# A change to a kernel

A Trainium2 kernel in Tile for eight cores. Each change is traced through the code before it is run; then its result is given, and at the end why.

## The inputs

From the reference program:

~~~python
kernel_name = 'mk_adaln_d1_jaxref_r4_e1bc7a'
_drawn_inputs = setup_float32
def setup_float32(seed: int=0):
    np.random.seed(seed)
    _w = jnp.asarray
    def _L0_attn_setup():
        import jax, jax.numpy as jnp
        import numpy as np
        B, S, HID = (4, 256, 256)
        H, D = (16, 64)
        NEG_INF = -10000000000.0
        def rope_alternate(inputs, position, min_timescale=1.0, max_timescale=10000.0):
            d = inputs.shape[-1]
            half = d // 2
            fraction = 2.0 * jnp.arange(half, dtype=jnp.float32) / d
            timescale = min_timescale * (max_timescale / min_timescale) ** fraction
            sinusoid = position[:, :, None, None] / timescale
            sin, cos = (jnp.sin(sinusoid), jnp.cos(sinusoid))
            first, second = jnp.split(inputs, 2, axis=-1)
            return jnp.concatenate([(first * cos - second * sin).astype(inputs.dtype), (second * cos + first * sin).astype(inputs.dtype)], axis=-1)
        key = jax.random.key(0)
        k1, k2, k3 = jax.random.split(key, 3)
        x = jax.random.normal(k1, (B, S, HID), dtype=jnp.float32)
        wqkv = jax.random.normal(k2, (HID, 3 * H * D), dtype=jnp.float32) * (1.0 / np.sqrt(HID))
        wo = jax.random.normal(k3, (H * D, HID), dtype=jnp.float32) * (1.0 / np.sqrt(H * D))
        return {'x': x, 'wqkv': wqkv, 'wo': wo}
    _L0_attn_in = _L0_attn_setup()
    def _L0_ffn_setup():
        import jax, jax.numpy as jnp
        import numpy as np
        NUM_EXPERTS = 8
        HIDDEN = 256
        FFN = 1024
        BATCH = 2
        SEQ = 512
        key = jax.random.key(0)
        k_x, k_g, k_u, k_d = jax.random.split(key, 4)
        scale_in = 1.0 / np.sqrt(HIDDEN)
        scale_mid = 1.0 / np.sqrt(FFN)
        return {'hidden_states': jax.random.normal(k_x, (BATCH, SEQ, HIDDEN), dtype=jnp.float32), 'Wg': jax.random.normal(k_g, (NUM_EXPERTS, HIDDEN, FFN), dtype=jnp.float32) * scale_in, 'Wu': jax.random.normal(k_u, (NUM_EXPERTS, HIDDEN, FFN), dtype=jnp.float32) * scale_in, 'Wd': jax.random.normal(k_d, (NUM_EXPERTS, FFN, HIDDEN), dtype=jnp.float32) * scale_mid}
    _L0_ffn_in = _L0_ffn_setup()
    _L0_c = _w((lambda *s: np.random.randn(*s).astype(np.float32) * 0.05)(8, 256))
    _L0_wmod = _w((lambda *s: np.random.randn(*s).astype(np.float32) * 0.05)(256, 6 * 256) * 256 ** (-0.5))
    _d = {'L0_attn_x': _L0_attn_in['x'], 'L0_attn_wqkv': _L0_attn_in['wqkv'], 'L0_attn_wo': _L0_attn_in['wo'], 'L0_ffn_Wg': _L0_ffn_in['Wg'], 'L0_ffn_Wu': _L0_ffn_in['Wu'], 'L0_ffn_Wd': _L0_ffn_in['Wd'], 'L0_c': _L0_c, 'L0_wmod': _L0_wmod}
    _x0 = _d['L0_attn_x']
    _d['L0_attn_x'] = jax.random.normal(jax.random.fold_in(jax.random.key(0), 1), (8, 512, 256), dtype=_x0.dtype)
    del _x0
    return _d
def setup_float32(seed=0):
    import zlib
    import numpy as np
    out = dict(_drawn_inputs(seed))
    spreads = {}
    factors = {}
    for name, (base, spread) in spreads.items():
        noise = np.random.default_rng([zlib.crc32(name.encode()), seed]).standard_normal(out[name].shape)
        drawn = base * np.exp(spread * noise) if base else spread * noise
        out[name] = jnp.asarray(drawn.astype(out[name].dtype))
    for name, factor in factors.items():
        out[name] = (out[name] * factor).astype(out[name].dtype)
    return out
def setup_inputs():
    return {k: jnp.asarray(v).astype(jnp.bfloat16) for k, v in setup_float32(0).items()}
~~~

## The kernel

This version passes the check below.

~~~python
import contextlib
import numpy as np
import ml_dtypes
import concourse.bass as bass
import concourse.tile as tile
from concourse import mybir
BF16 = mybir.dt.bfloat16
F32 = mybir.dt.float32
ALU = mybir.AluOpType
ACTF = mybir.ActivationFunctionType
P = 128
S = 512
NB = 4
HID = 256
KC = 2
H = 16
D = 64
FQ = H * D
E = 8
FFN = 1024
FT = FFN // P
EPS = 1e-5
def input_shard_spec():
    b = ("core_a", "core_b", "hbm")
    return {"L0_attn_x": (b, None, None), "L0_c": (b, None)}
def _rope_tables():
    half = D // 2
    fraction = 2.0 * np.arange(half, dtype=np.float64) / D
    timescale = 10000.0**fraction
    ang = np.arange(S, dtype=np.float64)[None, :] / timescale[:, None]
    cos, sin = np.cos(ang), np.sin(ang)
    ct = np.concatenate([cos] * 4, axis=0)
    st = np.concatenate([sin] * 4, axis=0)
    t = np.stack([ct, st, -st], axis=1).reshape(P, 3, 2, S // 2)
    return np.ascontiguousarray(t.transpose(0, 2, 1, 3)).reshape(P, 3 * S).astype(ml_dtypes.bfloat16)
class DstSplit:
    def __init__(self, halves):
        self.halves = halves
    def __getitem__(self, key):
        p, k, cols = key
        n = S // 2
        a = cols.start // n
        return self.halves[a][p, k, cols.start - a * n : cols.stop - a * n]
def kernel(tc, ins, outs):
    nc = tc.nc
    x_d, wqkv_d, wo_d = ins["L0_attn_x"], ins["L0_attn_wqkv"], ins["L0_attn_wo"]
    wg_d, wu_d, wd_d = ins["L0_ffn_Wg"], ins["L0_ffn_Wu"], ins["L0_ffn_Wd"]
    c_d, wmod_d = ins["L0_c"], ins["L0_wmod"]
    out = outs[0]
    rope_d = nc.inline_tensor(_rope_tables(), name="rope_tables")
    with contextlib.ExitStack() as stack:
        stack.enter_context(tc.manual_schedule())
        cp = stack.enter_context(tc.sbuf_pool(name="const", bufs=1))
        ps = stack.enter_context(tc.psum_pool(name="ps", bufs=1))
        def bank(tag, shape, dtype, bufs=1):
            return ps.tile(shape, dtype, name=tag, tag=tag, bufs=bufs)
        x_sb = cp.tile([P, NB, HID], BF16, name="x_sb")
        c_sb = cp.tile([P, KC], BF16, name="c_sb")
        wmod_sb = cp.tile([P, KC, 6 * HID], BF16, name="wmod_sb", tag="W6")
        wqkv_sb = cp.tile([P, KC, 3 * FQ], BF16, name="wqkv_sb", tag="W12")
        rope_sb = cp.tile([P, 2, 3, S // 2], BF16, name="rope_sb")
        wo_sb = cp.tile([P, FT, HID], BF16, name="wo_sb")
        def load_x(eng, hb):
            eng.dma_start(out=x_sb[:, 2 * hb : 2 * hb + 2], in_=x_d[0, hb * 256 : (hb + 1) * 256].rearrange("(i p) d -> p i d", p=P))
        def load_wmod(eng, lo, hi):
            eng.dma_start(out=wmod_sb[:, :, lo:hi], in_=wmod_d[:, lo:hi].rearrange("(k p) f -> p k f", p=P))
        def load_wqkv(eng, lo, hi):
            eng.dma_start(out=wqkv_sb[:, :, lo:hi], in_=wqkv_d[:, lo:hi].rearrange("(k p) f -> p k f", p=P))
        def load_rope(a):
            nc.sync.dma_start(out=rope_sb[:, a], in_=rope_d[:, a * 3 * S // 2 : (a + 1) * 3 * S // 2].rearrange("p (t s) -> p t s", t=3))
        load_x(nc.sync, 0)
        nc.scalar.dma_start(out=c_sb[:], in_=c_d[0].rearrange("(k p) -> p k", p=P))
        load_wmod(nc.sync, 0, 512)
        load_wqkv(nc.sync, FQ, FQ + S)
        load_wqkv(nc.sync, 0, S)
        load_rope(0)
        load_wqkv(nc.sync, FQ + S, 2 * FQ)
        load_wqkv(nc.sync, S, FQ)
        load_x(nc.sync, 1)
        load_wqkv(nc.sync, 2 * FQ, 3 * FQ)
        load_wmod(nc.sync, 512, 1536)
        load_rope(1)
        nc.sync.dma_start(out=wo_sb[:], in_=wo_d.rearrange("(k p) f -> p k f", p=P))
        wg_sb = [cp.tile([P, KC, FFN], BF16, name=f"wg{e}") for e in range(E)]
        wu_sb = [cp.tile([P, KC, FFN], BF16, name=f"wu{e}") for e in range(E)]
        wd_sb = [cp.tile([P, FT, HID], BF16, name=f"wd{e}") for e in range(E)]
        def load_expert(e, what):
            dst, src = ((wg_sb, wg_d), (wu_sb, wu_d), (wd_sb, wd_d))[what]
            nc.sync.dma_start(out=dst[e][:], in_=src[e].rearrange("(k p) f -> p k f", p=P))
        for what in range(3):
            load_expert(0, what)
        wsrc = cp.tile([P, S], BF16, name="wsrc", tag="M1")
        keep = lambda n=1: warm_up(n, None)
        nc.vector.memset(wsrc[:], 0.0)
        ident = cp.tile([P, P], BF16, name="ident")
        nc.gpsimd.memset(ident[:], 0.0)
        nc.gpsimd.affine_select(out=ident[:], in_=ident[:], compare_op=ALU.not_equal, fill=1.0, base=0, pattern=[[-1, P]], channel_multiplier=1)
        mask = cp.tile([P, S], BF16, name="mask")
        nc.gpsimd.memset(mask[:], 0.0)
        nc.gpsimd.affine_select(out=mask[:, S - P : S], in_=mask[:, S - P : S], compare_op=ALU.is_ge, fill=-8e10, base=0, pattern=[[-1, P]], channel_multiplier=1)
        mhalf = cp.tile([P, NB], F32, name="mhalf")
        nc.gpsimd.memset(mhalf[:], -0.5)
        wk = stack.enter_context(tc.sbuf_pool(name="work", bufs=2))
        st = cp.tile([P, NB, 6], F32, name="st")
        mv = cp.tile([P, 2, NB, 2], F32, name="mv")
        rs = cp.tile([P, 2, NB], F32, name="rs")
        def layer_norm_T(src, blocks, dstT, which):
            layer_norm_stats(src, blocks, which)
            layer_norm_apply(src, blocks, dstT, which)
        def layer_norm_stats(src, blocks, which):
            b0, b1 = blocks[0], blocks[-1] + 1
            for b in blocks:
                sb = wk.tile([P, 6], F32, name="bst", tag="bst")
                nc.vector.bn_stats(sb[:], src[:, b, :])
                nc.vector.bn_aggr(mv[:, which, b, :], sb[:])
            nc.vector.tensor_scalar(rs[:, which, b0:b1], in0=mv[:, which, b0:b1, 1], scalar1=EPS, scalar2=None, op0=ALU.add)
            nc.gpsimd.tensor_tensor(rs[:, which, b0:b1], in0=rs[:, which, b0:b1], in1=mhalf[:, b0:b1], op=ALU.pow)
        def layer_norm_x(src, b, which, tag="mx"):
            xn = wk.tile([P, HID], BF16, name="xn")
            nc.vector.tensor_scalar(xn[:], in0=src[:, b, :], scalar1=mv[:, which, b, 0:1], scalar2=rs[:, which, b : b + 1], op0=ALU.subtract, op1=ALU.mult)
            tp = bank(tag, [P, KC, P], BF16, 2 if tag in "gu" else 1)
            for k in range(KC):
                nc.tensor.transpose(tp[:, k, :], xn[:, k * P : (k + 1) * P], ident[:])
            return tp
        def layer_norm_affine(tp, b, dstT, which, on_dve=False):
            for k in range(KC):
                if on_dve:
                    nc.vector.tensor_scalar(dstT[:, k, b * P : (b + 1) * P], in0=tp[:, k, :], scalar1=modT[which][:, 2 + k : 3 + k], scalar2=modT[which][:, k : k + 1], op0=ALU.mult, op1=ALU.add)
                    continue
                nc.scalar.activation(dstT[:, k, b * P : (b + 1) * P], tp[:, k, :], ACTF.Identity, scale=modT[which][:, 2 + k : 3 + k], bias=modT[which][:, k : k + 1])
        def layer_norm_apply(src, blocks, dstT, which, tag="mx"):
            for b in blocks:
                layer_norm_affine(layer_norm_x(src, b, which, tag), b, dstT, which)
        HS = S // 2
        qT = [cp.tile([P, H // 4, 2, HS], BF16, name=f"qT{a}") for a in range(2)]
        kT = [cp.tile([P, H // 4, 2, HS], BF16, name=f"kT{a}") for a in range(2)]
        v_sb = [cp.tile([P, H, D + 1], BF16, name=f"v{b}", tag=f"v{b}") for b in range(NB)]
        for b in range(NB):
            nc.gpsimd.memset(v_sb[b][:, :, D : D + 1], 1.0)
        hT = [cp.tile([P, KC, HS], BF16, name=f"hT{a}") for a in range(2)]
        h2T = [cp.tile([P, KC, HS], BF16, name=f"h2T{a}") for a in range(2)]
        x1 = [cp.tile([P, HID], F32, name=f"x1{b}") for b in range(NB)]
        def qk_unit(a, which, tg, dve_add=False, tag="g"):
            dst, base = ((kT[a], FQ), (qT[a], 0))[which]
            A = bank(tag, [P, 2, HS], F32, 2)
            for s_ in range(2):
                c0 = base + (2 * tg + s_) * P
                for k in range(KC):
                    nc.tensor.matmul(A[:, s_, :], lhsT=wperm[:, k, c0 : c0 + P], rhs=hT[a][:, k, :], start=(k == 0), stop=(k == KC - 1))
            a_sb = wk.tile([P, 2, HS], BF16, name="a_sb", tag="hh", bufs=4)
            nc.scalar.copy(a_sb[:], A[:])
            def rope():
                t1 = wk.tile([P, 2, HS], BF16, name="t1", tag="s")
                t2 = wk.tile([P, 2, HS], BF16, name="t2", tag="u_sb")
                nc.vector.tensor_tensor(t1[:], in0=a_sb[:], in1=rope_sb[:, a, 0, :].unsqueeze(1).to_broadcast([P, 2, HS]), op=ALU.mult)
                nc.vector.tensor_tensor(t2[:], in0=a_sb[:], in1=rope_sb[:, a, 1:3, :], op=ALU.mult)
                (nc.vector if dve_add else nc.gpsimd).tensor_tensor(dst[:, tg, :, :], in0=t1[:], in1=t2[:, ::-1, :], op=ALU.add)
            return rope
        def v_unit(b, hh):
            a = b // 2
            vp = bank("g", [P, S], F32, 2)
            for k in range(KC):
                nc.tensor.matmul(vp[:], lhsT=hT[a][:, k, (b % 2) * P : (b % 2 + 1) * P], rhs=wqkv_sb[:, k, 2 * FQ + hh * S : 2 * FQ + (hh + 1) * S], start=(k == 0), stop=(k == KC - 1))
            eng = nc.scalar.copy if b < 2 or (b + hh) % 2 else nc.vector.tensor_copy
            eng(v_sb[b][:, hh * 8 : (hh + 1) * 8, :D], vp[:].rearrange("p (h d) -> p h d", d=D))
        GH = 4
        class Attn:
            def __init__(self, i, wide):
                self.i, self.W = i, (i + 1) * P
                self.wide = wide
                self.nmax = wk.tile([P, H], F32, name="nmax")
                self.rc = wk.tile([P, H], F32, name="rc")
                self.cx = wk.tile([P, H, D], BF16, name="cx", bufs=1)
                self.lgs, self.mls, self.pTs, self.cps = {}, {}, {}, {}
            def mx(self, shape, dtype):
                return bank("acc" if self.wide and shape[1] == GH else "mx", shape, dtype)
            def lg(self, p):
                i, W = self.i, self.W
                if i == 0 and p in (1, 3):
                    banks = [bank(t, [P, S], F32) for t in ("mx", "acc")]
                elif self.wide and p % 2:
                    banks = [bank("u", [P, S], F32, 2) for _ in range(2)]
                else:
                    banks = [bank(f"lg{o}", [P, S], F32) for o in range(2)]
                tg, j0 = p // 2, (p % 2) * 2
                for half in range((i + 2) // 2):
                    c0, c1 = half * HS, min(W, (half + 1) * HS)
                    for s_ in range(2):
                        for o in range(2):
                            r0 = (j0 + o) * 32
                            nc.tensor.matmul(banks[o][:, c0:c1], lhsT=qT[i // 2][r0 : r0 + 32, tg, s_, (i % 2) * P : (i % 2 + 1) * P], rhs=kT[half][r0 : r0 + 32, tg, s_, : c1 - c0], start=(s_ == 0), stop=(s_ == 1), tile_position=(r0, 0))
                self.lgs[p] = banks
            def ttr(self, p):
                W = self.W
                if self.wide:
                    pair = wk.tile([P, 2, HS], F32, name="mlp", tag="ml")
                    tiles = [pair[:, o, :] for o in range(2)]
                else:
                    tiles = [wk.tile([P, S], F32, name="ml", tag="ml") for o in range(2)]
                for o, lg in enumerate(self.lgs.pop(p)):
                    h = 2 * p + o
                    nc.vector.tensor_tensor_reduce(out=tiles[o][:, :W], in0=lg[:, :W], in1=mask[:, S - W : S], scale=-0.125, scalar=3.0e38, op0=ALU.add, op1=ALU.min, accum_out=self.nmax[:, h : h + 1])
                    self.mls[h] = tiles[o]
            def ex(self, p):
                i, W = self.i, self.W
                if p % 2 == 0:
                    self.pr = wk.tile([P, GH, W], BF16, name="pr", tag="pr")
                for o in range(2):
                    h = 2 * p + o
                    nc.scalar.activation(self.pr[:, h % GH, :], self.mls.pop(h)[:, :W], ACTF.Exp, scale=-1.0, bias=self.nmax[:, h : h + 1])
                if p % 2:
                    pT = wk.tile([P, GH * (i + 1), P], BF16, name="pT", tag="t" if self.wide and p % 4 == 1 else "pT")
                    nc.sync.dma_start_transpose(pT[:], self.pr[:].rearrange("p g w -> p (g w)"))
                    next_load(self, p)
                    self.pTs[p // 2] = pT
            def pv(self, g, tag=None):
                i, pT = self.i, self.pTs.pop(g)
                cps = bank(tag, [P, GH, D + 1], F32) if tag else self.mx([P, GH, D + 1], F32)
                for j in range(GH):
                    h = g * GH + j
                    for kb in range(i + 1):
                        nc.tensor.matmul(cps[:, j, :], lhsT=pT[:, j * (i + 1) + kb, :], rhs=v_sb[kb][:, h, :], start=(kb == 0), stop=(kb == i))
                self.cps[g] = cps
            def cxn(self, g):
                cps = self.cps.pop(g)
                sl = slice(g * GH, (g + 1) * GH)
                nc.vector.reciprocal(self.rc[:, sl], cps[:, :, D])
                nc.vector.tensor_tensor(self.cx[:, sl, :], in0=cps[:, :, :D], in1=self.rc[:, sl].unsqueeze(2).to_broadcast([P, GH, D]), op=ALU.mult)
            def ctp(self, g):
                cxf = self.cx[:].rearrange("p h d -> p (h d)")
                ctp = self.mx([P, 2, P], BF16)
                if g == 0:
                    self.cxT = wk.tile([P, FT, P], BF16, name="cxT", bufs=1)
                for k in range(2):
                    nc.tensor.transpose(ctp[:, k, :], cxf[:, (2 * g + k) * P : (2 * g + k + 1) * P], ident[:])
                nc.scalar.copy(self.cxT[:, 2 * g : 2 * g + 2], ctp[:])
            def wo(self):
                i = self.i
                wop = bank("u", [P, HID], F32, 2) if self.wide else bank("mx", [P, HID], F32)
                for k in range(FT):
                    nc.tensor.matmul(wop[:], lhsT=self.cxT[:, k, :], rhs=wo_sb[:, k, :], start=(k == 0), stop=(k == FT - 1))
                self.wop = wop
            def res(self):
                i, wop = self.i, self.wop
                nc.vector.tensor_tensor(x1[i][:], in0=wop[:], in1=x_sb[:, i, :], op=ALU.add)
                layer_norm_stats(X1(), [i], 1)
        class X1:
            def __getitem__(self, key):
                return x1[key[1]][:, :]
        LAG = 2
        class Ffn:
            def __init__(self, a, acc):
                self.a, self.acc = a, acc
                self.pairs = [(e, f) for e in range(E) for f in range(0, FT, 2)]
                self.hh = {}
            def up(self, n):
                e, f = self.pairs[n]
                g = bank("g", [P, 2, HS], F32, 2)
                u = bank("u", [P, 2, HS], F32, 2)
                for dstp, w in ((g, wg_sb[e]), (u, wu_sb[e])):
                    for j in range(2):
                        for k in range(KC):
                            nc.tensor.matmul(dstp[:, j, :], lhsT=w[:, k, (f + j) * P : (f + j + 1) * P], rhs=h2T[self.a][:, k, :], start=(k == 0), stop=(k == KC - 1))
                self.g, self.u = g, u
                self.t = wk.tile([P, 2, HS], F32, name="t")
                nc.scalar.activation(self.t[:], g[:], ACTF.Tanh, scale=0.5)
            def gate(self, n, pool_h):
                s = wk.tile([P, 2, HS], BF16, name="s")
                hh = wk.tile([P, 2, HS], BF16, name="hh", bufs=4)
                if pool_h:
                    u_sb = wk.tile([P, 2, HS], BF16, name="u_sb")
                    nc.scalar.copy(u_sb[:], self.u[:])
                nc.vector.scalar_tensor_tensor(s[:], in0=self.t[:], scalar=1.0, in1=self.g[:], op0=ALU.add, op1=ALU.mult)
                if pool_h:
                    nc.gpsimd.tensor_tensor(hh[:], in0=s[:], in1=u_sb[:], op=ALU.mult)
                else:
                    nc.vector.tensor_tensor(hh[:], in0=s[:], in1=self.u[:], op=ALU.mult)
                self.hh[n] = hh
            def down(self, n):
                if n < 0:
                    return
                e, f = self.pairs[n]
                hh = self.hh.pop(n)
                for j in range(2):
                    for b in range(2):
                        nc.tensor.matmul(self.acc[:, b, :], lhsT=hh[:, j, b * P : (b + 1) * P], rhs=wd_sb[e][:, f + j, :], start=(n == 0 and j == 0 and b == 0), stop=(n == len(self.pairs) - 1 and j == 1), skip_group_check=True)
        def finish(a, acc):
            mine = cp.tile([P, 2, HID], BF16, name=f"mine{a}", tag=f"M{a}")
            for b in range(2):
                tmp = wk.tile([P, HID], F32, name="tmp2", tag="tmp", bufs=1)
                nc.vector.tensor_tensor(tmp[:], in0=acc[:, b, :], in1=gates[:, 1, :], op=ALU.mult)
                nc.vector.tensor_tensor(mine[:, b, :], in0=tmp[:], in1=x1[2 * a + b][:], op=ALU.add)
            every = cp.tile([P, 8, 2 * HID], BF16, name=f"every{a}", tag=("W12", "W8")[a])
            with tc.collective(replica_groups=[list(range(8))], shared_outs=[every[:]], sems=1) as cc:
                (recv,) = cc.sems
                inc = cc.remote_dma_broadcast_einops(every[:], mine[:].rearrange("p b d -> p (b d)"), remote_sem=recv, repeat="R p f -> S p R f")
                cc.wait_inc(recv, inc, acquire=[every[:]])
            for r in range(8):
                nc.sync.dma_start(out=out[r, a * HS : (a + 1) * HS].rearrange("(i p) d -> p i d", p=P), in_=every[:, r, :].rearrange("p (i d) -> p i d", i=2))
        warm = bank("acc", [P, S], F32)
        def warm_up(n, warm=warm):
            warm = warm or bank("g", [P, S], F32, 2)
            for _ in range(n):
                nc.tensor.matmul(warm[:], lhsT=wsrc[:, :P], rhs=wsrc[:], start=True, stop=True)
        warm_up(8)
        layer_norm_stats(x_sb, [0, 1], 0)
        sc = cp.tile([P, KC], BF16, name="sc")
        scb = cp.tile([P, 2, KC, P], BF16, name="scb", tag="M0")
        modT = [cp.tile([P, 4], F32, name=f"modT{j}") for j in range(2)]
        gates = cp.tile([P, 2, HID], F32, name="gates")
        if True:
            th = wk.tile([P, KC], F32, name="th", bufs=1)
            nc.scalar.activation(th[:], c_sb[:], ACTF.Tanh, scale=0.5)
            tw = wk.tile([P, KC], F32, name="tw", bufs=1)
            nc.vector.scalar_tensor_tensor(tw[:], in0=th[:], scalar=1.0, in1=c_sb[:], op0=ALU.add, op1=ALU.mult)
            nc.vector.tensor_scalar(sc[:], in0=tw[:], scalar1=0.5, scalar2=None, op0=ALU.mult)
            lo = wk.tile([P, KC], F32, name="lo", bufs=1)
            nc.vector.scalar_tensor_tensor(lo[:], in0=tw[:], scalar=0.5, in1=sc[:], op0=ALU.mult, op1=ALU.subtract)
            nc.vector.tensor_copy(scb[:, 0], sc[:].unsqueeze(2).to_broadcast([P, KC, P]))
            nc.vector.tensor_copy(scb[:, 1], lo[:].unsqueeze(2).to_broadcast([P, KC, P]))
        def mod_columns(j0, vecs):
            mp = bank("mx", [P, 4], F32)
            for j, vec in enumerate(vecs):
                for hh in range(KC):
                    for k in range(KC):
                        nc.tensor.matmul(mp[:, 2 * j + hh : 2 * j + hh + 1], lhsT=wmod_sb[:, k, vec * HID + hh * P : vec * HID + hh * P + P], rhs=sc[:, k : k + 1], start=(k == 0), stop=(k == KC - 1))
            m = modT[j0 // 4]
            nc.vector.tensor_copy(m[:, 0:2], mp[:, 0:2])
            nc.vector.tensor_scalar(m[:, 2:4], in0=mp[:, 2:4], scalar1=1.0, scalar2=None, op0=ALU.add)
        mod_columns(0, (0, 1))
        warm_up(3)
        tps = [layer_norm_x(x_sb, b, 0, f"lg{b}") for b in range(2)]
        warm_up(4)
        wperm = cp.tile([P, KC, 2 * FQ], BF16, name="wperm", tag="W8")
        def build_wperm(base, hf, eng):
            c0 = base + hf * S
            for k in range(KC):
                src = wqkv_sb[:, k, c0 : c0 + S].rearrange("p (g j s c) -> p s g j c", g=2, j=4, s=2)
                dst = wperm[:, k, c0 : c0 + S].rearrange("p (g s j c) -> p s g j c", g=2, s=2, j=4)
                for s_ in range(2):
                    eng.tensor_copy(dst[:, s_], src[:, s_])
        def gate_mm(j):
            vec = (2, 5)[j]
            gp = bank("g", [P, HID], F32, 2)
            for q in range(2):
                for k in range(KC):
                    nc.tensor.matmul(gp[:], lhsT=scb[:, q, k, :], rhs=wmod_sb[:, k, vec * HID : (vec + 1) * HID], start=(q == 0 and k == 0), stop=(q == 1 and k == KC - 1))
            nc.scalar.copy(gates[:, j, :], gp[:])
        def gate_fix(j):
            g_ = gates[:, j, :]
            sg = wk.tile([P, HID], F32, name="sg", tag="tmp", bufs=1)
            nc.gpsimd.tensor_scalar(sg[:], in0=g_, scalar1=0.0, scalar2=2.0, op0=ALU.is_ge, op1=ALU.mult)
            nc.gpsimd.tensor_scalar(sg[:], in0=sg[:], scalar1=-1.0, scalar2=None, op0=ALU.add)
            nc.gpsimd.tensor_tensor(g_, in0=sg[:], in1=g_, op=ALU.mult)
            nc.gpsimd.tensor_scalar(g_, in0=g_, scalar1=0.25, scalar2=(1.0 if j == 0 else 0.5), op0=ALU.max, op1=ALU.mult)
            nc.gpsimd.tensor_tensor(g_, in0=sg[:], in1=g_, op=ALU.mult)
        def fold_gate():
            for k in range(0, FT, 2):
                w = wo_sb[:, k : k + 2, :]
                nc.gpsimd.tensor_tensor(w, in0=w, in1=gates[:, 0, :].unsqueeze(1).to_broadcast([P, 2, HID]), op=ALU.mult)
        loads = [(e, w) for e in range(1, E) for w in range(3)]
        def next_load(at, p):
            n = (1, 1, 2, 2)[at.i]
            if at.i == 1 and p > 3:
                n = 0
            for _ in range(n):
                if loads:
                    load_expert(*loads.pop(0))
        build_wperm(FQ, 0, nc.vector)
        build_wperm(0, 0, nc.gpsimd)
        build_wperm(FQ, 1, nc.gpsimd)
        build_wperm(0, 1, nc.gpsimd)
        for b in range(2):
            layer_norm_affine(tps[b], b, DstSplit(hT), 0, b == 1)
        K, Q = 0, 1
        pend = []
        def unit(a, which, tg, dve_add=False, tag="g"):
            pend.append(qk_unit(a, which, tg, dve_add, tag))
        def flush(n=1):
            for _ in range(n):
                if pend:
                    pend.pop(0)()
        at0, at1 = Attn(0, True), Attn(1, True)
        ats = [(at0, p) for p in range(8)] + [(at1, p) for p in range(8)]
        def lg_idx(n):
            if n < 16:
                ats[n][0].lg(ats[n][1])
        unit(0, K, 0, True)
        unit(0, Q, 0, True, "u")
        flush()
        unit(0, K, 1)
        flush()
        unit(0, Q, 1, False, "u")
        lg_idx(0)
        flush()
        unit(0, K, 2, True)
        lg_idx(1)
        flush()
        unit(0, Q, 2, False, "u")
        at0.ttr(0)
        at0.ex(0)
        flush()
        unit(0, K, 3)
        at0.ttr(1)
        at0.ex(1)
        flush()
        lg_idx(2)
        unit(0, Q, 3, False, "u")
        lg_idx(3)
        at0.ttr(2)
        at0.ex(2)
        flush()
        v_unit(0, 0)
        at0.ttr(3)
        at0.ex(3)
        flush()
        lg_idx(4)
        v_unit(0, 1)
        lg_idx(5)
        seq = {}
        def at_idx(n, *fns):
            seq.setdefault(n, []).extend(fns)
        layer_norm_stats(x_sb, [2, 3], 0)
        at_idx(4, lambda: at0.pv(0), lambda: v_unit(1, 0))
        at_idx(5, lambda: at0.cxn(0), lambda: mod_columns(4, (3, 4)), lambda: gate_mm(0), lambda: gate_fix(0))
        at_idx(6, lambda: at0.pv(1), lambda: v_unit(1, 1), fold_gate)
        at_idx(7, lambda: at0.cxn(1), lambda: at0.ctp(0), keep)
        at_idx(8, lambda: at0.pv(2), lambda: layer_norm_apply(x_sb, [2], DstSplit(hT), 0, "g"), keep)
        at_idx(9, lambda: at0.cxn(2), lambda: at0.ctp(1), keep)
        at_idx(10, lambda: at0.pv(3), lambda: layer_norm_apply(x_sb, [3], DstSplit(hT), 0, "g"), keep)
        at_idx(11, lambda: at0.cxn(3), lambda: at0.ctp(2), keep)
        at_idx(12, keep, lambda: unit(1, K, 0))
        at_idx(13, lambda: at1.pv(0), lambda: at0.ctp(3), keep)
        at_idx(14, lambda: unit(1, Q, 0), lambda: at1.cxn(0))
        at_idx(15, lambda: at0.wo(), flush)
        for n in range(4, 16):
            at, p = ats[n]
            at.ttr(p)
            lg_idx(n + 2)
            at.ex(p)
            for fn in seq.get(n, []):
                fn()
        at1.pv(1, "lg0")
        at0.res()
        at1.ctp(0)
        at1.cxn(1)
        unit(1, K, 1)
        flush()
        at1.pv(2, "lg1")
        layer_norm_apply(X1(), [0], DstSplit(h2T), 1, "g")
        unit(1, Q, 1, False, "u")
        at1.cxn(2)
        at1.ctp(1)
        at1.pv(3, "acc")
        flush()
        at1.cxn(3)
        v_unit(2, 0)
        at1.ctp(2)
        at1.ctp(3)
        at1.wo()
        at1.res()
        v_unit(2, 1)
        flush()
        unit(1, K, 2)
        v_unit(3, 0)
        layer_norm_apply(X1(), [1], DstSplit(h2T), 1)
        flush()
        v_unit(3, 1)
        acc = bank("acc", [P, 2, HID], F32)
        fa = Ffn(0, acc)
        at2 = Attn(2, False)
        at3 = Attn(3, False)
        NP = len(fa.pairs)
        front, back = {}, {}
        def at_slot(d, n, fn):
            d.setdefault(n, []).append(fn)
        steps = []
        for at in (at2, at3):
            for p in range(8):
                steps.append((at, p))
        for m, (at, p) in enumerate(steps):
            n = int(m * 26 / 16)
            at_slot(back, n, lambda at=at, p=p: (at.lg(p), at.ttr(p)))
            at_slot(front, n + 1, lambda at=at, p=p: at.ex(p))
            if p % 2:
                at_slot(back, n + 4, lambda at=at, p=p: (at.pv(p // 2), at.cxn(p // 2)))
                at_slot(back, n + 5, lambda at=at, p=p: at.ctp(p // 2))
            if p == 7:
                at_slot(back, n + 6, lambda at=at: (at.wo(), at.res()))
        at_slot(back, 25, lambda: layer_norm_apply(X1(), [2], DstSplit(h2T), 1))
        at_slot(back, 1, lambda: (unit(1, Q, 2), flush()))
        at_slot(back, 3, lambda: (unit(1, K, 3), flush()))
        at_slot(back, 5, lambda: (unit(1, Q, 3), flush()))
        for n in range(NP):
            fa.up(n)
            for fn in front.pop(n, []):
                fn()
            fa.gate(n, n % 4 != 3)
            fa.down(n - LAG)
            for fn in back.pop(n, []):
                fn()
        for n in range(NP - LAG, NP):
            fa.down(n)
        for d in (front, back):
            for n in sorted(d):
                for fn in d[n]:
                    fn()
        layer_norm_apply(X1(), [3], DstSplit(h2T), 1)
        acc_a, acc = acc, bank("lg0", [P, 2, HID], F32)
        fb = Ffn(1, acc)
        gate_mm(1)
        gate_fix(1)
        for n in range(NP):
            fb.up(n)
            fb.gate(n, False)
            fb.down(n - LAG)
            if n == 6:
                finish(0, acc_a)
        for n in range(NP - LAG, NP):
            fb.down(n)
        finish(1, acc)
~~~

## The check

Each version is built for the chip and then run in the instruction-level simulator with its race detector on. The run must end, and the outputs must be finite and agree with the reference within bounds. A version can fail by a data race, a semaphore race, a deadlock, NaN or inf, wrong values, a read of memory that it has not written, or a refusal by the build. The simulator fills memory that was never written with NaN and refuses most reads of bytes that still belong to an earlier tile. Tile gives a tile its slot at its first write; tiles of one tag take their slots in the order in which the code first writes them, while other ready work may be reordered; a deadlock over slots is found when the kernel is built.

## Change 1, to the kernel above

~~~diff
--- before.py
+++ after.py
@@ -34,13 +34,13 @@
     t = np.stack([ct, st, -st], axis=1).reshape(P, 3, 2, S // 2)
     return np.ascontiguousarray(t.transpose(0, 2, 1, 3)).reshape(P, 3 * S).astype(ml_dtypes.bfloat16)
 class DstSplit:
-    def __init__(self, halves):
-        self.halves = halves
+    def __init__(self, parts):
+        self.parts = parts
     def __getitem__(self, key):
         p, k, cols = key
-        n = S // 2
+        n = S // len(self.parts)
         a = cols.start // n
-        return self.halves[a][p, k, cols.start - a * n : cols.stop - a * n]
+        return self.parts[a][p, k, cols.start - a * n : cols.stop - a * n]
 def kernel(tc, ins, outs):
     nc = tc.nc
     x_d, wqkv_d, wo_d = ins["L0_attn_x"], ins["L0_attn_wqkv"], ins["L0_attn_wo"]
@@ -138,7 +138,7 @@
         for b in range(NB):
             nc.gpsimd.memset(v_sb[b][:, :, D : D + 1], 1.0)
         hT = [cp.tile([P, KC, HS], BF16, name=f"hT{a}") for a in range(2)]
-        h2T = [cp.tile([P, KC, HS], BF16, name=f"h2T{a}") for a in range(2)]
+        h2T = [cp.tile([P, KC, P], BF16, name=f"h2T{b}") for b in range(NB)]
         x1 = [cp.tile([P, HID], F32, name=f"x1{b}") for b in range(NB)]
         def qk_unit(a, which, tg, dve_add=False, tag="g"):
             dst, base = ((kT[a], FQ), (qT[a], 0))[which]
@@ -165,9 +165,9 @@
             eng(v_sb[b][:, hh * 8 : (hh + 1) * 8, :D], vp[:].rearrange("p (h d) -> p h d", d=D))
         GH = 4
         class Attn:
-            def __init__(self, i, wide):
+            def __init__(self, i, wide, late=99):
                 self.i, self.W = i, (i + 1) * P
-                self.wide = wide
+                self.wide, self.late = wide, late
                 self.nmax = wk.tile([P, H], F32, name="nmax")
                 self.rc = wk.tile([P, H], F32, name="rc")
                 self.cx = wk.tile([P, H, D], BF16, name="cx", bufs=1)
@@ -178,7 +178,7 @@
                 i, W = self.i, self.W
                 if i == 0 and p in (1, 3):
                     banks = [bank(t, [P, S], F32) for t in ("mx", "acc")]
-                elif self.wide and p % 2:
+                elif self.wide and p % 2 and p < self.late:
                     banks = [bank("u", [P, S], F32, 2) for _ in range(2)]
                 else:
                     banks = [bank(f"lg{o}", [P, S], F32) for o in range(2)]
@@ -249,26 +249,26 @@
                 return x1[key[1]][:, :]
         LAG = 2
         class Ffn:
-            def __init__(self, a, acc):
-                self.a, self.acc = a, acc
-                self.pairs = [(e, f) for e in range(E) for f in range(0, FT, 2)]
-                self.hh = {}
+            def __init__(self, units):
+                self.units = units
+                self.hh, self.acc = {}, {}
+                self.seen = {}
             def up(self, n):
-                e, f = self.pairs[n]
-                g = bank("g", [P, 2, HS], F32, 2)
-                u = bank("u", [P, 2, HS], F32, 2)
+                blk, e, f = self.units[n]
+                g = bank("g", [P, 4, P], F32, 2)
+                u = bank("u", [P, 4, P], F32, 2)
                 for dstp, w in ((g, wg_sb[e]), (u, wu_sb[e])):
-                    for j in range(2):
+                    for j in range(4):
                         for k in range(KC):
-                            nc.tensor.matmul(dstp[:, j, :], lhsT=w[:, k, (f + j) * P : (f + j + 1) * P], rhs=h2T[self.a][:, k, :], start=(k == 0), stop=(k == KC - 1))
+                            nc.tensor.matmul(dstp[:, j, :], lhsT=w[:, k, (f + j) * P : (f + j + 1) * P], rhs=h2T[blk][:, k, :], start=(k == 0), stop=(k == KC - 1))
                 self.g, self.u = g, u
-                self.t = wk.tile([P, 2, HS], F32, name="t")
+                self.t = wk.tile([P, 4, P], F32, name="t")
                 nc.scalar.activation(self.t[:], g[:], ACTF.Tanh, scale=0.5)
             def gate(self, n, pool_h):
-                s = wk.tile([P, 2, HS], BF16, name="s")
-                hh = wk.tile([P, 2, HS], BF16, name="hh", bufs=4)
+                s = wk.tile([P, 4, P], BF16, name="s")
+                hh = wk.tile([P, 4, P], BF16, name="hh", bufs=4)
                 if pool_h:
-                    u_sb = wk.tile([P, 2, HS], BF16, name="u_sb")
+                    u_sb = wk.tile([P, 4, P], BF16, name="u_sb")
                     nc.scalar.copy(u_sb[:], self.u[:])
                 nc.vector.scalar_tensor_tensor(s[:], in0=self.t[:], scalar=1.0, in1=self.g[:], op0=ALU.add, op1=ALU.mult)
                 if pool_h:
@@ -279,24 +279,36 @@
             def down(self, n):
                 if n < 0:
                     return
-                e, f = self.pairs[n]
+                blk, e, f = self.units[n]
                 hh = self.hh.pop(n)
-                for j in range(2):
-                    for b in range(2):
-                        nc.tensor.matmul(self.acc[:, b, :], lhsT=hh[:, j, b * P : (b + 1) * P], rhs=wd_sb[e][:, f + j, :], start=(n == 0 and j == 0 and b == 0), stop=(n == len(self.pairs) - 1 and j == 1), skip_group_check=True)
-        def finish(a, acc):
-            mine = cp.tile([P, 2, HID], BF16, name=f"mine{a}", tag=f"M{a}")
-            for b in range(2):
+                a = blk // 2
+                first = a not in self.acc
+                if first:
+                    self.acc[a] = bank(("acc", "lg0")[a], [P, 2, HID], F32)
+                self.seen[blk] = self.seen.get(blk, 0) + 1
+                for j in range(4):
+                    nc.tensor.matmul(self.acc[a][:, blk % 2, :], lhsT=hh[:, j, :], rhs=wd_sb[e][:, f + j, :], start=(first and j == 0), stop=(self.seen[blk] == 2 * E and j == 3), skip_group_check=True)
+        mines = {}
+        def finish_blocks(acc, blocks, tag, last=False):
+            nb = len(blocks)
+            a = blocks[0] // 2
+            if a not in mines:
+                mines[a] = cp.tile([P, 2, HID], BF16, name=f"mine{a}", tag=f"M{a}")
+            c0 = blocks[0] % 2
+            mine = mines[a][:, c0 : c0 + nb, :]
+            for b in blocks:
                 tmp = wk.tile([P, HID], F32, name="tmp2", tag="tmp", bufs=1)
-                nc.vector.tensor_tensor(tmp[:], in0=acc[:, b, :], in1=gates[:, 1, :], op=ALU.mult)
-                nc.vector.tensor_tensor(mine[:, b, :], in0=tmp[:], in1=x1[2 * a + b][:], op=ALU.add)
-            every = cp.tile([P, 8, 2 * HID], BF16, name=f"every{a}", tag=("W12", "W8")[a])
+                nc.vector.tensor_tensor(tmp[:], in0=acc[:, b % 2, :], in1=gates[:, 1, :], op=ALU.mult)
+                nc.vector.tensor_tensor(mines[a][:, b % 2, :], in0=tmp[:], in1=x1[b][:], op=ALU.add)
+            every = cp.tile([P, 8, nb * HID], BF16, name=f"every{blocks[0]}", tag=tag)
             with tc.collective(replica_groups=[list(range(8))], shared_outs=[every[:]], sems=1) as cc:
                 (recv,) = cc.sems
-                inc = cc.remote_dma_broadcast_einops(every[:], mine[:].rearrange("p b d -> p (b d)"), remote_sem=recv, repeat="R p f -> S p R f")
+                inc = cc.remote_dma_broadcast_einops(every[:], mine.rearrange("p b d -> p (b d)"), remote_sem=recv, repeat="R p f -> S p R f")
                 cc.wait_inc(recv, inc, acquire=[every[:]])
-            for r in range(8):
-                nc.sync.dma_start(out=out[r, a * HS : (a + 1) * HS].rearrange("(i p) d -> p i d", p=P), in_=every[:, r, :].rearrange("p (i d) -> p i d", i=2))
+            r0 = blocks[0] * P
+            for q in range(2):
+                for b in range(nb):
+                    (nc.scalar if last and q else nc.sync).dma_start(out=out[q * 4 : q * 4 + 4, r0 + b * P : r0 + (b + 1) * P].rearrange("r p d -> p r d"), in_=every[:, q * 4 : q * 4 + 4, b * HID : (b + 1) * HID])
         warm = bank("acc", [P, S], F32)
         def warm_up(n, warm=warm):
             warm = warm or bank("g", [P, S], F32, 2)
@@ -359,10 +371,10 @@
                 w = wo_sb[:, k : k + 2, :]
                 nc.gpsimd.tensor_tensor(w, in0=w, in1=gates[:, 0, :].unsqueeze(1).to_broadcast([P, 2, HID]), op=ALU.mult)
         loads = [(e, w) for e in range(1, E) for w in range(3)]
+        def slot_load():
+            load_expert(*loads.pop(0))
         def next_load(at, p):
-            n = (1, 1, 2, 2)[at.i]
-            if at.i == 1 and p > 3:
-                n = 0
+            n = (1, 1, 0, 0)[at.i]
             for _ in range(n):
                 if loads:
                     load_expert(*loads.pop(0))
@@ -380,7 +392,7 @@
             for _ in range(n):
                 if pend:
                     pend.pop(0)()
-        at0, at1 = Attn(0, True), Attn(1, True)
+        at0, at1 = Attn(0, True), Attn(1, True, 4)
         ats = [(at0, p) for p in range(8)] + [(at1, p) for p in range(8)]
         def lg_idx(n):
             if n < 16:
@@ -421,101 +433,89 @@
         def at_idx(n, *fns):
             seq.setdefault(n, []).extend(fns)
         layer_norm_stats(x_sb, [2, 3], 0)
+        gate_mm(0)
+        gate_fix(0)
+        fold_gate()
         at_idx(4, lambda: at0.pv(0), lambda: v_unit(1, 0))
-        at_idx(5, lambda: at0.cxn(0), lambda: mod_columns(4, (3, 4)), lambda: gate_mm(0), lambda: gate_fix(0))
-        at_idx(6, lambda: at0.pv(1), lambda: v_unit(1, 1), fold_gate)
+        at_idx(5, lambda: at0.cxn(0), lambda: mod_columns(4, (3, 4)))
+        at_idx(6, lambda: at0.pv(1), lambda: v_unit(1, 1))
         at_idx(7, lambda: at0.cxn(1), lambda: at0.ctp(0), keep)
-        at_idx(8, lambda: at0.pv(2), lambda: layer_norm_apply(x_sb, [2], DstSplit(hT), 0, "g"), keep)
+        at_idx(8, lambda: at0.pv(2), keep)
         at_idx(9, lambda: at0.cxn(2), lambda: at0.ctp(1), keep)
-        at_idx(10, lambda: at0.pv(3), lambda: layer_norm_apply(x_sb, [3], DstSplit(hT), 0, "g"), keep)
-        at_idx(11, lambda: at0.cxn(3), lambda: at0.ctp(2), keep)
-        at_idx(12, keep, lambda: unit(1, K, 0))
-        at_idx(13, lambda: at1.pv(0), lambda: at0.ctp(3), keep)
-        at_idx(14, lambda: unit(1, Q, 0), lambda: at1.cxn(0))
-        at_idx(15, lambda: at0.wo(), flush)
-        for n in range(4, 16):
+        at_idx(10, lambda: at0.pv(3), lambda: at0.ctp(2), keep)
+        at_idx(11, lambda: at0.cxn(3), lambda: at0.ctp(3), keep)
+        at_idx(12, lambda: at0.wo(), lambda: layer_norm_apply(x_sb, [2], DstSplit(hT), 0, "g"), keep)
+        at_idx(13, lambda: at0.res(), lambda: layer_norm_apply(X1(), [0], DstSplit(h2T), 1))
+        NIDX = 14
+        for n in range(4, NIDX):
             at, p = ats[n]
             at.ttr(p)
-            lg_idx(n + 2)
+            if n + 2 < NIDX:
+                lg_idx(n + 2)
             at.ex(p)
             for fn in seq.get(n, []):
                 fn()
-        at1.pv(1, "lg0")
-        at0.res()
-        at1.ctp(0)
-        at1.cxn(1)
-        unit(1, K, 1)
-        flush()
-        at1.pv(2, "lg1")
-        layer_norm_apply(X1(), [0], DstSplit(h2T), 1, "g")
-        unit(1, Q, 1, False, "u")
-        at1.cxn(2)
-        at1.ctp(1)
-        at1.pv(3, "acc")
-        flush()
-        at1.cxn(3)
-        v_unit(2, 0)
-        at1.ctp(2)
-        at1.ctp(3)
-        at1.wo()
-        at1.res()
-        v_unit(2, 1)
-        flush()
-        unit(1, K, 2)
-        v_unit(3, 0)
-        layer_norm_apply(X1(), [1], DstSplit(h2T), 1)
-        flush()
-        v_unit(3, 1)
-        acc = bank("acc", [P, 2, HID], F32)
-        fa = Ffn(0, acc)
-        at2 = Attn(2, False)
-        at3 = Attn(3, False)
-        NP = len(fa.pairs)
+        at0.wide = at1.wide = False
+        at2, at3 = Attn(2, False), Attn(3, False)
+        FS = [0, 4]
+        units = [(0, e, f) for e in range(6) for f in FS] + [(1, e, f) for e in range(6) for f in FS]
+        units += [(b, e, f) for e in (6, 7) for b in (0, 1) for f in FS]
+        units += [(b, e, f) for b in (2, 3) for e in range(E) for f in FS]
+        ffn = Ffn(units)
+        NP = len(units)
         front, back = {}, {}
-        def at_slot(d, n, fn):
-            d.setdefault(n, []).append(fn)
-        steps = []
-        for at in (at2, at3):
+        def at_slot(d, n, *fns):
+            d.setdefault(n, []).extend(fns)
+        def pair(at, p, n):
+            at_slot(back, n, lambda: (at.lg(p), at.ttr(p)))
+            at_slot(front, n + 1, lambda: at.ex(p))
+        def fin(at, g, n):
+            at_slot(back, n, lambda: (at.pv(g), at.cxn(g)))
+            at_slot(back, n + 1, lambda: at.ctp(g))
+        def close(at, i, n):
+            at_slot(back, n, lambda: (at.wo(), at.res()))
+            at_slot(back, n + 2, lambda: layer_norm_apply(X1(), [i], DstSplit(h2T), 1))
+        def qk(which, tg, n):
+            at_slot(back, n, lambda: (unit(1, which, tg, False, "gu"[which]), flush()))
+        for n in range(13):
+            at_slot(front, n, slot_load)
+        pair(at1, 6, 0)
+        pair(at1, 7, 1)
+        fin(at1, 0, 0)
+        fin(at1, 1, 2)
+        fin(at1, 2, 4)
+        fin(at1, 3, 6)
+        close(at1, 1, 8)
+        at_slot(back, 0, lambda: layer_norm_apply(x_sb, [3], DstSplit(hT), 0))
+        qk(K, 0, 2)
+        qk(Q, 0, 3)
+        qk(K, 1, 5)
+        qk(Q, 1, 7)
+        qk(K, 2, 9)
+        qk(Q, 2, 11)
+        qk(K, 3, 13)
+        qk(Q, 3, 15)
+        for n, (b, hh) in zip((4, 6, 20, 22), ((2, 0), (2, 1), (3, 0), (3, 1))):
+            at_slot(back, n, lambda b=b, hh=hh: v_unit(b, hh))
+        s2 = [8, 9, 10, 11, 13, 14, 16, 17]
+        s3 = [19, 21, 23, 24, 26, 27, 29, 30]
+        for at, sl in ((at2, s2), (at3, s3)):
             for p in range(8):
-                steps.append((at, p))
-        for m, (at, p) in enumerate(steps):
-            n = int(m * 26 / 16)
-            at_slot(back, n, lambda at=at, p=p: (at.lg(p), at.ttr(p)))
-            at_slot(front, n + 1, lambda at=at, p=p: at.ex(p))
-            if p % 2:
-                at_slot(back, n + 4, lambda at=at, p=p: (at.pv(p // 2), at.cxn(p // 2)))
-                at_slot(back, n + 5, lambda at=at, p=p: at.ctp(p // 2))
-            if p == 7:
-                at_slot(back, n + 6, lambda at=at: (at.wo(), at.res()))
-        at_slot(back, 25, lambda: layer_norm_apply(X1(), [2], DstSplit(h2T), 1))
-        at_slot(back, 1, lambda: (unit(1, Q, 2), flush()))
-        at_slot(back, 3, lambda: (unit(1, K, 3), flush()))
-        at_slot(back, 5, lambda: (unit(1, Q, 3), flush()))
+                pair(at, p, sl[p])
+                if p % 2:
+                    fin(at, p // 2, sl[p] + 4)
+            close(at, at.i, sl[7] + 6)
+        at_slot(back, 33, lambda: gate_mm(1), lambda: gate_fix(1))
+        at_slot(back, 42, lambda: finish_blocks(ffn.acc[0], [0, 1], "W12"))
+        at_slot(back, 51, lambda: finish_blocks(ffn.acc[1], [2], "W8"))
         for n in range(NP):
-            fa.up(n)
-            for fn in front.pop(n, []):
+            ffn.up(n)
+            for fn in front.get(n, []):
                 fn()
-            fa.gate(n, n % 4 != 3)
-            fa.down(n - LAG)
-            for fn in back.pop(n, []):
+            ffn.gate(n, n < 36 and n % 4 != 3)
+            ffn.down(n - LAG)
+            for fn in back.get(n, []):
                 fn()
         for n in range(NP - LAG, NP):
-            fa.down(n)
-        for d in (front, back):
-            for n in sorted(d):
-                for fn in d[n]:
-                    fn()
-        layer_norm_apply(X1(), [3], DstSplit(h2T), 1)
-        acc_a, acc = acc, bank("lg0", [P, 2, HID], F32)
-        fb = Ffn(1, acc)
-        gate_mm(1)
-        gate_fix(1)
-        for n in range(NP):
-            fb.up(n)
-            fb.gate(n, False)
-            fb.down(n - LAG)
-            if n == 6:
-                finish(0, acc_a)
-        for n in range(NP - LAG, NP):
-            fb.down(n)
-        finish(1, acc)
+            ffn.down(n)
+        finish_blocks(ffn.acc[1], [3], "W6", True)
~~~

### Trace

1. Hunks in order.
- `DstSplit`: chunk width becomes `S // len(self.parts)`.
- `h2T`: four `[P, KC, P]` tiles, one per block, instead of two.
- `Attn`: `late` limits the use of the `u` banks in `lg`.
- `Ffn`: units `(blk, e, f)`, four FFN tiles per unit; `down` creates `acc`/`lg0` lazily.
- `finish_blocks`: three collectives; tags M0, M1, W12, W8, W6; output DMAs of four ranks each.
- `slot_load`, `next_load`: the expert loads are redistributed.
- Index loop: 14 trips; gate 0 moves earlier.
- One FFN loop of 64 units with slot tables `front` and `back`.

2. `DstSplit`. With two parts n=256 and with four n=128. For `h2T`, block b gives a=b and columns 0:128; for `hT`, block 3 gives a=1 and columns 128:256. Both fit. `h2T` takes the same bytes in total as before.

3. FFN arithmetic. `FS = [0, 4]` with j in 0..3 covers f+j = 0..7. `g` and `u` are `[P,4,128]` F32, one 2 KiB bank each. Units 0–11 are block 0, 12–23 block 1, 24–31 both for experts 6 and 7, 32–47 block 2, 48–63 block 3. Each block gets 16 units, so `self.seen[blk] == 2 * E` closes it.

4. PSUM flags. Does the missing start flag for block 1 add stale data? `start=(first and j == 0)` clears the written bits over the whole bank at block 0's first matmul. The Trainium skill's PSUM page says a later matmul without the flag overwrites where the bit is clear; block 1 uses columns 256–511, still clear. Block 3 in `lg0` is the same case. Closed.

5. Bank lifetimes. `acc` is first written by `down(0)` at n=2; its previous user, at0's context group 3, ends at `cxn(3)` in trip 11. After `at0.wide = at1.wide = False`, later contexts use `mx`. `lg0` is first written as an accumulator by `down(32)` at n=34; the last logits pair is at `s3[7]`=30, with its `ttr` in the same slot. Every `mx` use in a slot is consumed before the next one in the code. Closed.

6. Expert loads. 21 are listed. Before the loop, at0 takes 4 and at1 takes 3 (p=1, 3, 5). `front` 0..12 take 13 and at1's p=7 takes 1 at slot 2: 21 exactly, so `loads.pop(0)` never meets an empty list. Is any weight read first? `up(2)` needs 2 loads and has 9. `up(10)` with e=5 needs 14 and has 7+10+1=18. At n=13 all are issued, before block 1's expert 1 at n=14. `down(10)` comes at n=12, after the last load. Closed.

7. Attention inputs. at2's pairs at 8, 10, 13, 16 open groups 0–3; K/Q come at 2/3, 5/7, 9/11, 13/15. `v_unit(2,*)` at 4 and 6 precede `pv` at 13; `v_unit(3,*)` at 20 and 22 precede 25. `pend` is empty before the loop (8 units, 8 flushes), so each `flush()` pops its own rope. `hT[1]` is filled by trip 12 and back 0, before `qk(K, 0, 2)`.

8. Context and residual. at1's `ctp` run at 1, 3, 5, 7, `wo` at 8, `h2T[1]` at 10, read at n=12. at2's `ctp` run at 14, 16, 19, 22, `wo` at 23, `h2T[2]` at 25, read at 32. at3: `wo` at 36, `h2T[3]` at 38, read at 48. `cx` and `cxT` with one buffer pass in that order: at3 writes `cx` first at 25, after at2's `wo`. Closed.

9. Logits slot. `late=4` sends at1's p=5 to `lg0`/`lg1`. `lg(5)` is coded in trip 11, but `ttr(4)`, which frees those banks, is in trip 12. Can PE and DVE block each other? `ttr(4)` needs `lg(4)` (trip 10) and a free `ml` slot (`ex(2)`, trip 10). DVE work between is `cxn(3)`, which needs `pv(3)` of trip 10. None of it lies behind `lg(5)` on PE. PE waits and then goes on: no cycle.

10. Tag `t`, two buffers. at1 p=1 and p=5 place `pT` there; their `pv` now lie at back 0 and back 4, yet `up(0)` writes a `t` tile earlier. The tanh of unit 0 therefore waits for `at1.pv(0)`. PE reaches it through `up(0)` and `lg(6)`; `lg(6)` needs `ttr(5)` of trip 13, and `pv(0)` needs `mx`, released by the affine step of trip 13, ahead of the tanh on ScalarE. So `pv(0)` runs and frees a slot.

11. Next trip of the same tag. `pT` of p=5 still holds one slot until `pv(2)` at back 4. `up(1)` can take the slot that unit 0's `gate` frees, since slots come from a free pool; DVE reaches that gate once the tanh is done. If slots rotated strictly, the tanh of unit 1 would wait for `pv(2)`, while `up(3)` on PE, ahead of `pv(2)`, would wait for a `g` bank held by gate 1: a cycle. With a free pool there is none, and `t` is merely single-buffered until slot 4.

12. Other rotating tiles. `pT` of at2 is written at fronts 10, 12, 15, 18 and read at backs 13, 15, 18, 21: never more than two live. at3: 22, 25, 28, 31 against 25, 28, 31, 34. Non-wide `ml` takes two tiles per pair and `ex` runs at the next front, before the next `ttr`. `hh` has at most three live plus one `a_sb`: four buffers.

13. Early gate. `gate_mm(0)` reads wmod columns 512–767, and `fold_gate` writes `wo_sb`; both loads are issued earlier, and `at0.wo()` follows in trip 12. `gate_mm(1)` at 33 reads `wmod_sb` and `scb` before W6 and M0 are reused at the end and at 42.

14. Finish. `finish_blocks` at 42 comes after `down(31)` at 33. At 51, block 2 closed at n=49, while block 3 adds into the other half of `lg0`. Does the DVE read collide with PE? Both name one tile, and Tile serializes two engines on one bank. The skill's PSUM page allows a synchronised read while a group is open. W12 (12288 B) holds 8192; W8 (8192 B) and W6 (6144 B) each hold 4096. `wqkv_sb` ends at 22 and `wperm` at 15. The two `mine1` halves are separate columns.

15. Output. `out[q*4:q*4+4, ...]` as `p r d` and `every[:, q*4:q*4+4, ...]` are both `[128, 4, 256]`; q, b and the three calls cover every row once. Partitions stay in dim 0, as the SBUF page requires. Closed.

16. Weighing. No missing writer, flag error or space growth shows. The riskiest access is the early `t` write of `up(0)` and `up(1)` against at1's transposed tiles; `pv(0)` at back 0 and unit 0's gate close it, given slots from a free pool. A build that rotated them would deadlock. The forecast is a pass.

Verdict before the run: it passes the check (chance of passing: 74 in 100).

### Result

The version passed the check.

## Why change 1 passed

A near version deadlocked:

~~~text
concourse.bass_interp.DeadlockException: Deadlock detected!
Tile acc_2424 (needed by I-2425, InstMatmult from kernel.py::290) is waiting for a slot of tag 'acc' (without tag= or offset=, a tile's tag is its name) of pool 'ps' (bufs=1); all of that tag's slots are held by acc_838.
If the tiles on a line above must be live at the same time, raise bufs= for their tag or give some of them another tag.
Core 0, ins I-2426, InstMatmult from kernel.py::290 deadlocked waiting for instruction I-2425, InstMatmult from kernel.py::290 to start in instruction I-2426
[cut]
~~~

From that version to this one:

~~~diff
--- before.py
+++ after.py
@@ -285,5 +285,5 @@
                 first = a not in self.acc
                 if first:
-                    self.acc[a] = bank("acc", [P, 2, HID], F32)
+                    self.acc[a] = bank(("acc", "lg0")[a], [P, 2, HID], F32)
                 self.seen[blk] = self.seen.get(blk, 0) + 1
                 for j in range(4):
@@ -372,6 +372,8 @@
                 nc.gpsimd.tensor_tensor(w, in0=w, in1=gates[:, 0, :].unsqueeze(1).to_broadcast([P, 2, HID]), op=ALU.mult)
         loads = [(e, w) for e in range(1, E) for w in range(3)]
+        def slot_load():
+            load_expert(*loads.pop(0))
         def next_load(at, p):
-            n = (1, 1, 2, 2)[at.i]
+            n = (1, 1, 0, 0)[at.i]
             for _ in range(n):
                 if loads:
@@ -444,5 +446,5 @@
         at_idx(11, lambda: at0.cxn(3), lambda: at0.ctp(3), keep)
         at_idx(12, lambda: at0.wo(), lambda: layer_norm_apply(x_sb, [2], DstSplit(hT), 0, "g"), keep)
-        at_idx(13, lambda: at0.res(), lambda: unit(1, K, 0), lambda: layer_norm_apply(X1(), [0], DstSplit(h2T), 1))
+        at_idx(13, lambda: at0.res(), lambda: layer_norm_apply(X1(), [0], DstSplit(h2T), 1))
         NIDX = 14
         for n in range(4, NIDX):
@@ -476,4 +478,6 @@
         def qk(which, tg, n):
             at_slot(back, n, lambda: (unit(1, which, tg, False, "gu"[which]), flush()))
+        for n in range(13):
+            at_slot(front, n, slot_load)
         pair(at1, 6, 0)
         pair(at1, 7, 1)
@@ -483,5 +487,6 @@
         fin(at1, 3, 6)
         close(at1, 1, 8)
-        at_slot(back, 1, lambda: flush(), lambda: layer_norm_apply(x_sb, [3], DstSplit(hT), 0))
+        at_slot(back, 0, lambda: layer_norm_apply(x_sb, [3], DstSplit(hT), 0))
+        qk(K, 0, 2)
         qk(Q, 0, 3)
         qk(K, 1, 5)
~~~

The easiest place to break is the second accumulator. `down(32)`, at n=34, opens block 2's sums, while blocks 0 and 1 stay unread until `finish_blocks(ffn.acc[0], [0, 1], "W12")` in back slot 42. `bank(("acc", "lg0")[a], [P, 2, HID], F32)` gives the new sums another slot. By then `lg0` is free: at3's last `lg`/`ttr` pair is in slot 30.

The near version wrote `bank("acc", [P, 2, HID], F32)` for both, with one buffer. Its message says `acc_2424` waits for the only slot, "held by acc_838", likely the first accumulator. The cycle follows from the code: `down(32)` on PE waits for slot 42's DVE reads; those stand behind gates whose `up` matmuls, such as `up(42)`, stand behind `down(32)` on PE. The deciding rule is the one-buffer tag, from the code and the message. The other changed hunks, on loads, on the `qk` placement and on the slot of block 3's `layer_norm_apply`, do not remove that overlap. In the kernel before the change, `finish(0, acc_a)` also ran late, but there too the second accumulator was `lg0`.

On a chip. No chip run of this version is shown, and a pass in the simulator leaves that open.

The trace in hindsight. The forecast was right. Step 5 decided it, with `lg0` first written as an accumulator by `down(32)` at n=34 after the pair at 30; step 14 gives the late reads.
Step 11 is false in "`up(3)` on PE, ahead of `pv(2)`, would wait for a `g` bank held by gate 1": under strict rotation back slot 2's `unit(1, K, 0)` takes that bank and `up(3)` meets gate 2's. Step 9's "DVE work between is `cxn(3)`" holds from `lg(5)` to `ttr(4)`; counted from `lg(4)` in trip 10, `ttr(3)` of trip 11 stands there too, but its `lg(3)` is issued in trip 9, so no cycle. Step 1 is false in "Index loop: 14 trips": `range(4, NIDX)` with `NIDX = 14` makes ten trips, numbered 4 to 13; nothing later rests on that count. The pass settles the doubt over tag `t` for this build; the strict-rotation cycle was not run.

To carry over. When two accumulators of a lazily opened PSUM tag overlap in time, compare the slot where the second is first written with the slot where the first is last read, and check that the reader does not stand behind the writer's queue.
